# Cross-attention long convolution followed by a top-8 routed mixture of experts

A Trainium2 kernel in raw Bass, and a series of changes to it. Each change is traced through the code, then its result is given.

The first phase, `mix_and_route`, walks 74 steps in ten blocks of at most eight: PE transposes tiles through `ps0` and `ps1`, runs the Toeplitz convolution into `yps`, and the vector engine normalises, chooses experts and assigns list positions. Every eight token tiles form one routing round, in which `ranks` fills `ps1`, `assign` turns it into `place` and fills `toki`, and Pool scatters 64 indirect DMAs into `lists`. After `plan` has built a tile table, `feed_forward` walks 544 routed tiles, 64 shared tiles and 64 summing tiles with two slots each for `idx` and `xg`. Within a phase, engines are ordered by semaphores that count up from zero, with waits computed from the step, round, tile or expert number. On the vector engine itself, `link` increments `dve_seq` and waits for it between dependent instructions.

## The inputs

The reference program's inputs, by name, type and shape:

~~~text
x: float32 [16, 512, 1024]
ctx_2048: float32 [16, 512, 1024]
L0_xattn_ssm_kernel: float32 [64, 1024]
L0_xattn_D: float32 [64]
L0_ffn_router_w: float32 [1024, 32]
L0_ffn_router_bias: float32 [32]
L0_ffn_w_gate: float32 [32, 1024, 512]
L0_ffn_w_up: float32 [32, 1024, 512]
L0_ffn_w_down: float32 [32, 512, 1024]
L0_ffn_sw_gate: float32 [1024, 1024]
L0_ffn_sw_up: float32 [1024, 1024]
L0_ffn_sw_down: float32 [1024, 1024]
~~~

## The kernel

This version passes the check below. Parts that the changes do not touch are left out, as marked.

~~~python
import concourse.bass as bass
from concourse import mybir
from contextlib import ExitStack
F32 = mybir.dt.float32
F32R = mybir.dt.float32r
I32 = mybir.dt.int32
ALU = mybir.AluOpType
ACT = mybir.ActivationFunctionType
AXX = mybir.AxisListType.X
P = 128
B, CH, L = 16, 512, 1024
HD = 8
HEADS = CH // HD
PAIRS = HD * (HD + 1) // 2
LB = L // P
CG = 32
HPG = CG // HD
BT = P // CG
TPG = B // BT
NTOK = B * CH
NTILE = NTOK // P
NH = B // 2 * PAIRS
EPS = 1e-5
E, EG, GSZ, TKG, K = 32, 8, 4, 4, 8
I, SI = 512, 1024
SCALE = 2.5
RB = 8
LIST = NTOK
LROWS = LIST // P
EXPERT_TILES = NTOK * K // P + E
SH0 = EXPERT_TILES
SH1 = SH0 + NTILE
TILES = SH1 + NTILE
TCOLS = -(-TILES // P)
NE = E + SI // I
GU, DN = 4, 2
UNITS = GU + DN
C_ID, C_REV, C_TRI, C_ONE = 0, 128, 256, 384
C_GT = 512
C_EB = C_GT + EG * EG
C_TOK = C_EB + E
C_T = C_TOK + RB
C_EPS = C_T + TCOLS
C_N = C_EPS + 1
F_EXPERT, F_FIRST, F_ROW, F_START, F_END = range(5)
FIELDS = 5
# ... lines 47 to 62 left out
    def __init__(self, sem):
        self.sem, self.n = sem, 0
    def link(self, eng, ins):
        ins.then_inc(self.sem, 1)
        self.n += 1
        eng.wait_ge(self.sem, self.n)
    def restart(self, eng):
        eng.sem_clear(self.sem)
        self.n = 0
class Step:
    def __init__(self, block, u):
        self.block, self.u = block, u
    def n(self, k):
        return 8 * self.block + (self.u - k)
    def half(self, k):
        return 4 * self.block + (self.u - k) // 2
    def group(self, k):
        return 2 * self.block + (self.u - k) // 4
    def slot(self, k):
        return (self.u - k) % 2
    def quarter(self, k):
        return (self.u - k) % 4
    def gslot(self, k):
        return (self.u - k) // 4 % 2
    def on(self, k):
        return not isinstance(self.block, int) or 0 <= self.n(k) < 64
    def past(self, k):
        return self.n(k) if not isinstance(self.block, int) else min(max(self.n(k), 0), 64)
NORM, INS, TOEP, KVS, CONV, SECOND, OUT, ROUTE = 0, 1, 4, 4, 5, 6, 9, 10
LOOPED = (2, 8)
BLOCKS = 10
STEPS = 74
def walk(eng, step, chain=None):
    for block in range(LOOPED[0]):
        for u in range(8):
            step(Step(block, u))
    with eng.Fori(0, LOOPED[1] - LOOPED[0]) as turn:
        block = turn + LOOPED[0]
        if chain:
            chain.restart(eng)
        for u in range(8):
            step(Step(block, u))
    if chain:
        chain.restart(eng)
    for block in range(LOOPED[1], BLOCKS):
        for u in range(8):
            if 8 * block + u < STEPS:
                step(Step(block, u))
def wait(eng, sem, value):
    if not isinstance(value, int) or value > 0:
        eng.wait_ge(sem, value)
def settle(pool, turns):
    pool.sem_inc(turns, 1)
def channel_rows(t, group, quarter):
    v = t.rearrange("(q b) (g c) l -> g q c b l", b=BT, c=CG)
    return v[bass.ds(group, 1), quarter].rearrange("o c b l -> (o c) b l")
def batch_rows(t, group, batch):
    return t[batch, bass.ds(group * CG, CG), :]
def mix_and_route(nc, A, keep):
    x, ctx, kern, dvec, rw, bias = A["x"], A["ctx"], A["kern"], A["dvec"], A["rw"], A["bias"]
    kpad, x2d, xnd, lists = A["kpad"], A["x2d"], A["xnd"], A["lists"]
    es = ExitStack()
    with es:
        def sb(name, shape, dt=F32):
            return es.enter_context(nc.sbuf_tensor(name, shape, dt))
        def sem(name):
            return es.enter_context(nc.semaphore(name))
# ... lines 130 to 174 left out
        yps = [es.enter_context(nc.psum_tensor(f"yps{i}", [P, 2, 512], F32)) for i in range(2)]
        ps0 = es.enter_context(nc.psum_tensor("ps0", [P, 2 * 512], F32))
        ps1 = es.enter_context(nc.psum_tensor("ps1", [P, 2 * 512], F32))
        setup_ld, kp_zero, kp_ready = sem("setup_ld"), sem("kp_zero"), sem("kp_ready")
        kpad_st, lists_st = sem("kpad_st"), sem("lists_st")
        x_ld, c_ld = [sem(f"x_ld{i}") for i in range(2)], [sem(f"c_ld{i}") for i in range(2)]
        t_ld, r_ld = [sem(f"t_ld{i}") for i in range(2)], [sem(f"r_ld{i}") for i in range(2)]
        x2_st, xn_st = [sem(f"x2_st{i}") for i in range(2)], [sem(f"xn_st{i}") for i in range(2)]
# ... lines 183 to 185 left out
        xin_mm, xin_copied = sem("xin_mm"), sem("xin_copied")
        ctx_mm, ctx_copied = sem("ctx_mm"), sem("ctx_copied")
        kv_built, conv_done = sem("kv_built"), sem("conv_done")
        y_mm, y_copied = sem("y_mm"), sem("y_copied")
        first_half, second_half = sem("first_half"), sem("second_half")
        out_mm, out_added = sem("out_mm"), sem("out_added")
        x2T_mm, x2T_copied = sem("x2T_mm"), sem("x2T_copied")
        lg_mm, lg_copied, scored = sem("lg_mm"), sem("lg_copied"), sem("scored")
        chose, rank_mm, rank_used = sem("chose"), sem("rank_mm"), sem("rank_used")
        placed, listed = sem("placed"), sem("listed")
        dve_seq, pool_turns = sem("dve_seq"), sem("pool_turns")
        block = es.enter_context(nc.Block())
        @block.sync
        def _(sp):
            sp.dma_start(kp[:, P - 1:P - 1 + L], kern).then_inc(setup_ld, 16)
            sp.dma_start(sd_in[0:HEADS, 0:1], dvec.rearrange("(h o) -> h o", o=1)).then_inc(setup_ld, 16)
            sp.dma_start(con[:, :], A["con"]).then_inc(setup_ld, 16)
            sp.dma_start(rws[:, :, :], rw.rearrange("(k p) e -> p k e", p=P)).then_inc(setup_ld, 16)
            sp.dma_start(biasb[:, :], bias.rearrange("(o e) -> o e", o=1).to_broadcast([P, E]))\
                .then_inc(setup_ld, 16)
            sp.wait_ge(kp_zero, 2)
            sp.dma_start(lists[0:E * LIST, :].rearrange("(p n) o -> p (n o)", p=P), zero_i)\
                .then_inc(lists_st, 16)
            sp.dma_start(lists[E * LIST:, :].rearrange("(p n) o -> p (n o)", p=P),
                         A["tokens"].rearrange("(p n) o -> p (n o)", p=P)).then_inc(lists_st, 16)
            sp.wait_ge(kp_ready, 1)
            sp.dma_start(kpad, kp).then_inc(kpad_st, 16)
            sp.wait_ge(kpad_st, 16)
            def step(s):
                if s.on(NORM):
                    wait(sp, xin_mm, s.past(NORM + 1))
                    sp.dma_start(xin[s.slot(NORM)][:, :],
                                 channel_rows(x, s.group(NORM), s.quarter(NORM)))\
                        .then_inc(x_ld[s.slot(NORM)], 16)
                    wait(sp, ctx_mm, s.past(NORM + 1))
                    sp.dma_start(cin[s.slot(NORM)][:, :],
                                 channel_rows(ctx, s.group(NORM), s.quarter(NORM)))\
                        .then_inc(c_ld[s.slot(NORM)], 16)
                k = TOEP - 1
                if s.on(k):
                    wait(sp, toep_mm, s.past(k + 1))
                    src = bass.AP(tensor=kpad.tensor, offset=s.n(k) * (L + P),
                                  ap=[[1, P], [1, L]])
                    sp.dma_start(traw[s.slot(k)][:, :], src).then_inc(t_ld[s.slot(k)], 16)
                k = OUT - 1
                if s.on(k):
                    wait(sp, x2_st[s.slot(k)], 16 * s.half(k))
                    for b in range(BT):
                        sp.dma_start(xres[s.slot(k)][b * CG:(b + 1) * CG, :],
                                     batch_rows(x, s.group(k), s.quarter(k) * BT + b))\
                            .then_inc(r_ld[s.slot(k)], 16)
            walk(sp, step)
        @block.gpsimd
        def _(pool):
            def step(s):
                if s.on(OUT):
                    pool.wait_ge(normed2, s.n(OUT) + 1)
                    pool.dma_start(x2d[bass.ds(s.n(OUT) * P, P), :], xres[s.slot(OUT)][:, :])\
                        .then_inc(x2_st[s.slot(OUT)], 16)
                    pool.dma_start(xnd[bass.ds(s.n(OUT) * P, P), :], xn2[s.slot(OUT)][:, :])\
                        .then_inc(xn_st[s.slot(OUT)], 16)
                if routes(s, 2):
                    list_tokens(s.block - 2)
            def list_tokens(r):
                pool.wait_ge(placed, r + 1)
                settle(pool, pool_turns)
                for t in range(RB):
                    for k in range(K):
                        pool.indirect_dma_start(
                            out=lists, out_offset=bass.IndirectOffsetOnAxis(ap=place[:, t, k:k + 1], axis=0),
                            in_=toki[:, t:t + 1], in_offset=None).then_inc(listed, 16)
            pool.wait_ge(lists_st, 32)
            walk(pool, step)
            list_tokens(NTILE // RB - 1)
            pool.wait_ge(listed, 16 * NTILE * K)
            for i in range(2):
                pool.wait_ge(x2_st[i], 16 * NTILE // 2)
                pool.wait_ge(xn_st[i], 16 * NTILE // 2)
        @block.scalar
        def _(act):
            def copy_y(s, lb):
                if not s.on(CONV):
                    return
                n = s.n(CONV)
# ... lines 270 to 281 left out
            def step(s):
                if s.on(TOEP):
                    n = s.n(TOEP)
                    act.wait_ge(toep_mm, n + 1)
                    wait(act, conv_done, s.past(TOEP + 1) if isinstance(n, int) else n - 1)
                    act.activation(toep[s.slot(TOEP)][:, :], ps0[:, :], ACT.Copy).then_inc(toep_copied, 1)
                for lb in range(3):
# ... lines 289 to 299 left out
                if s.on(INS):
                    act.wait_ge(ctx_mm, s.n(INS) + 1)
                    if not isinstance(s.block, int) or s.group(INS) >= 2:
                        act.wait_ge(kv_built, HPG * (s.group(INS) - 1))
                    copy_tile(s, ps1, kT).then_inc(ctx_copied, 1)
# ... lines 305 to 324 left out
        def _(dve):
            seq = Chain(dve_seq)
            def link(ins):
                seq.link(dve, ins)
# ... lines 329 to 332 left out
            def times_queries(s, k, half):
# ... lines 334 to 337 left out
                R = LB * B // 2
                dve.wait_ge(y_copied, 8 * n + (4 if half == 0 else 8))
                if half == 0:
                    dve.wait_ge(xin_copied, TPG * (s.group(k) + 1))
# ... lines 342 to 351 left out
                dve.tensor_reduce(q, prod[:, :, :, :], AXX, ALU.add)\
                    .then_inc(second_half if half else first_half, 1)
                dve.wait_ge(second_half if half else first_half, n + 1)
            def step(s):
                if s.on(SECOND):
                    times_queries(s, SECOND, 1)
                if s.on(NORM):
                    n, xt = s.n(NORM), xin[s.slot(NORM)]
                    dve.wait_ge(x_ld[s.slot(NORM)], 16 * (s.half(NORM) + 1))
                    statistics(xt, st_in, mv_in).then_inc(var_in, 1)
                    dve.wait_ge(sqrt_in, n + 1)
# ... lines 363 to 380 left out
                if s.on(KVS):
                    n, h = s.n(KVS), s.quarter(KVS)
                    kk = kT[s.gslot(KVS)][:, :, HD * h:HD * h + HD]
                    dve.wait_ge(ctx_copied, TPG * (s.group(KVS) + 1))
                    wait(dve, conv_done, s.past(KVS + 1) if isinstance(n, int) else n - 1)
                    at = 0
                    for i in range(HD):
# ... lines 388 to 396 left out
            def choose(r):
# ... lines 398 to 400 left out
                two = sb_[:, :, :].rearrange("p t (g a c) -> p (t g) a c", a=2, c=2)
                dve.tensor_tensor(pm[:, :, 0:2], two[:, :, :, 0], two[:, :, :, 1], ALU.max)
                link(dve.tensor_tensor(pm[:, :, 2:4], two[:, :, :, 0], two[:, :, :, 1], ALU.min))
                g = gs[:, :, :].rearrange("p t g -> p (t g)")
                gb = gsel[:, :, :].rearrange("p t g -> p (t g)")
                dve.tensor_tensor(g, pm[:, :, 0], pm[:, :, 1], ALU.max)
                dve.tensor_tensor(gb, pm[:, :, 0], pm[:, :, 1], ALU.min)
                link(dve.tensor_tensor(pm[:, :, 2], pm[:, :, 2], pm[:, :, 3], ALU.max))
                link(dve.tensor_tensor(gb, gb, pm[:, :, 2], ALU.max))
                link(dve.tensor_tensor(g, g, gb, ALU.add))
                other = gs[:, :, :].rearrange("p t (o g) -> p t o g", o=1).to_broadcast([P, RB, EG, EG])
# ... lines 412 to 425 left out
                for t in range(RB):
                    last = dve.max(top[:, t, :], msk[:, t, :])
                link(last)
                for t in range(RB):
# ... lines 430 to 441 left out
            def assign(r):
                dve.wait_ge(rank_mm, r + 1)
                total = ps1[:, 512:512 + RB * E].rearrange("p (t e) -> p t e", e=E)
                link(dve.tensor_copy(runs[:, 0, :], cnt[:, :]))
                for t in range(RB):
                    link(dve.tensor_tensor(runs[:, t + 1, :], runs[:, t, :], total[:, t, :], ALU.add))
                dve.tensor_copy(cnt[:, :], runs[:, RB, :])
                link(dve.tensor_tensor(key[:, :, :], runs[:, 0:RB, :],
                                       ps1[:, 0:RB * E].rearrange("p (t e) -> p t e", e=E), ALU.add))
                dve.tensor_tensor(key[:, :, :], key[:, :, :],
                                  con[:, C_EB:C_EB + E].rearrange("p (o e) -> p o e", o=1)
                                  .to_broadcast([P, RB, E]), ALU.add).then_inc(rank_used, 1)
                dve.wait_ge(rank_used, r + 1)
                link(dve.scalar_tensor_tensor(out=key[:, :, :], in0=key[:, :, :], scalar=1.0,
                                              in1=chosen[:, :, :], op0=ALU.add, op1=ALU.mult))
                for t in range(RB):
                    last = dve.max(top[:, t, :], key[:, t, :])
                link(last)
                link(dve.tensor_tensor(wide, key[:, :, :].rearrange("p t (o e) -> p t o e", o=1)
                                       .to_broadcast([P, RB, K, E]),
                                       top[:, :, :].rearrange("p t (k o) -> p t k o", o=1)
                                       .to_broadcast([P, RB, K, E]), ALU.is_equal))
                link(dve.tensor_tensor(wide, wide, wn[:, :, :].rearrange("p t (o e) -> p t o e", o=1)
                                       .to_broadcast([P, RB, K, E]), ALU.mult))
                dve.tensor_reduce(wpick[:, bass.ds(r * RB, RB), :], wide, AXX, ALU.add)
                link(dve.tensor_scalar(vslot[:, bass.ds(r * RB, RB), :], top[:, :, :], -1.0, None, ALU.add))
                wait(dve, listed, 16 * RB * K * r)
                link(dve.tensor_scalar(place[:, :, :], top[:, :, :], -1.0, None, ALU.add))
                link(dve.tensor_copy(toki[:, :], tokf[:, :]))
                dve.tensor_scalar(tokf[:, :], tokf[:, :], float(RB * P), None, ALU.add)\
                    .then_inc(placed, 1)
            dve.memset(kp[:, 0:P - 1], 0.0).then_inc(kp_zero, 1)
            dve.memset(zero_i, 0).then_inc(kp_zero, 1)
            dve.memset(kp[:, P - 1 + L:P + L], 0.0)
            dve.memset(cnt[:, :], 0.0)
            dve.wait_ge(setup_ld, 80)
            link(dve.tensor_copy(tokf[:, :], con[:, C_TOK:C_TOK + RB]))
            dve.tensor_tensor(kp[:, P - 1:P], kp[:, P - 1:P], sd_in[0:HEADS, 0:1], ALU.add)\
                .then_inc(kp_ready, 1)
            dve.wait_ge(kp_ready, 1)
            dve.wait_ge(kpad_st, 16)
            dve.wait_ge(lists_st, 32)
            walk(dve, step, seq)
            assign(NTILE // RB - 1)
        @block.tensor
        def _(pe):
            def free0(s, toep_now=0, xin_now=0):
                wait(pe, toep_copied, s.past(TOEP) + toep_now)
                wait(pe, xin_copied, s.past(INS) + xin_now)
                wait(pe, x2T_copied, s.past(ROUTE))
            def free1(s, out_now=0, ctx_now=0, routed=0):
                wait(pe, out_added, s.past(OUT) + out_now)
                wait(pe, ctx_copied, s.past(INS) + ctx_now)
                wait(pe, lg_copied, s.past(ROUTE) + routed)
                done = s.block - 2 + (s.u > 2)
                wait(pe, rank_used, done if not isinstance(s.block, int) else max(done, 0))
            def conv(s, lb):
                if not s.on(CONV):
                    return
                n, sl = s.n(CONV), s.slot(CONV)
                if lb == 0:
                    pe.wait_ge(kv_built, n + 1)
                    pe.wait_ge(toep_copied, n + 1)
                m = 8 * n + lb
                wait(pe, y_copied, max(m - 1, 0) if isinstance(m, int) else m - 1)
                for d in range(lb + 1):
                    for half in range(2):
                        row = (lb - d) * B + half * B // 2
                        last = pe.matmul(yps[lb % 2][:, half, 0:NH], toep[sl][:, d * P:(d + 1) * P],
                                         kv[sl][:, row:row + B // 2, :],
                                         start=(d == 0), stop=(d == lb))
                last.then_inc(y_mm, 1)
                if lb == LB - 1:
                    pe.nop().then_inc(conv_done, 1)
            def step(s):
# ... lines 517 to 532 left out
                if s.on(INS):
                    pe.wait_ge(normed, s.n(INS) + 1)
                    free0(s, toep_now=int(s.on(TOEP)))
                    for m in range(LB):
                        last = pe.transpose(ps0[:, m * P:(m + 1) * P],
# ... lines 538 to 540 left out
                if s.on(INS):
                    pe.wait_ge(c_ld[s.slot(INS)], 16 * (s.half(INS) + 1))
                    free1(s, out_now=int(s.on(OUT)))
                    for m in range(LB):
                        last = pe.transpose(ps1[:, m * P:(m + 1) * P],
# ... lines 546 to 565 left out
            def ranks(s, r):
                pe.wait_ge(chose, r + 1)
                wait(pe, out_added, s.past(OUT) + int(s.on(OUT)))
                wait(pe, ctx_copied, s.past(INS) + int(s.on(INS)))
                wait(pe, lg_copied, s.past(ROUTE) + int(s.on(ROUTE)))
                m = chosen[:, :, :].rearrange("p t e -> p (t e)")
                pe.matmul(ps1[:, 0:RB * E], con[:, C_TRI:C_TRI + P], m, start=True, stop=True)
# ... lines 573 to 577 left out
def routes(s, u):
    return s.u == u and (not isinstance(s.block, int) or 2 <= s.block)
def plan(nc, A, keep):
    es = ExitStack()
    with es:
        def sb(name, shape, dt=F32):
            return es.enter_context(nc.sbuf_tensor(name, shape, dt))
# ... lines 585 to 603 left out
        seq_sem = es.enter_context(nc.semaphore("plan_seq"))
        tab_ready = es.enter_context(nc.semaphore("tab_ready"))
        tab_st = es.enter_context(nc.semaphore("tab_st"))
        tab_ld = es.enter_context(nc.semaphore("tab_ld"))
        block = es.enter_context(nc.Block())
        @block.sync
        def _(sp):
            sp.wait_ge(tab_ready, 1)
            sp.dma_start(A["tabd"].rearrange("(c p k) -> p c k", p=P, k=FIELDS), tab[:, :, :])\
                .then_inc(tab_st, 16)
            sp.wait_ge(tab_st, 16)
            sp.dma_start(table[:, :], A["tabd"].rearrange("(o n) -> o n", o=1)).then_inc(tab_ld, 16)
            sp.dma_start(fields[:, :, :].rearrange("p t k -> p (t k)"),
                         A["tabd"].rearrange("(o n) -> o n", o=1).to_broadcast([P, TCOLS * P * FIELDS]))\
                .then_inc(tab_ld, 16)
            sp.wait_ge(tab_ld, 32)
        @block.vector
        def _(dve):
            seq = Chain(seq_sem)
            def link(ins):
                seq.link(dve, ins)
# ... lines 625 to 629 left out
            link(dve.tensor_scalar(shift[:, :], cnt[:, :], float(-LIST), None, ALU.add))
            link(dve.tensor_scalar(nt[:, E - 1:E], tend[:, E - 2:E - 1], -1.0, float(SH0), ALU.mult, ALU.add))
            dve.memset(nt[:, E:E + 1], float(NTILE))
            dve.memset(tend[:, E - 1:E], float(SH0))
            link(dve.memset(tend[:, E:E + 1], float(SH1)))
            tn = con[:, C_T:C_T + TCOLS].rearrange("p (c o) -> p c o", o=1).to_broadcast([P, TCOLS, NE - 1])
# ... lines 636 to 667 left out
            link(dve.scalar_tensor_tensor(out=orow[:, :], in0=over[:, :], scalar=float(2 * NTOK * K),
                                          in1=rows[:, :], op0=ALU.mult, op1=ALU.add))
class Tile:
    def __init__(self, first, u=0, turn=0, shared=False, sums=False):
        self.first, self.u, self.turn, self.fixed = first, u, turn, isinstance(turn, int)
        self.shared, self.sums = shared, sums
    def n(self, k=0):
        return self.first + self.u + k + 2 * self.turn
    def slot(self, k=0):
        return (self.first + self.u + k) % 2
    def half(self, k=0):
        return (self.first + self.u + k) // 2 + self.turn
    def on(self, k=0):
        return not self.fixed or 0 <= self.n(k) < TILES
ROUTED_TURNS = SH0 // 2
SHARED_TURNS = NTILE // 2
SUM_TURNS = NTILE // 2 - 3
def walk_tiles(eng, tile, before_sums=None):
    tile(Tile(0))
    with eng.Fori(0, ROUTED_TURNS) as turn:
        for u in range(2):
            tile(Tile(1, u, turn))
    with eng.Fori(0, SHARED_TURNS) as turn:
        for u in range(2):
            tile(Tile(SH0 + 1, u, turn, shared=True))
    if before_sums:
        before_sums()
    tile(Tile(SH1 + 1, sums=True))
    with eng.Fori(0, SUM_TURNS) as turn:
        for u in range(2):
            tile(Tile(SH1 + 2, u, turn, sums=True))
    for t in range(SH1 + 2 + 2 * SUM_TURNS, TILES + 1):
        tile(Tile(t, sums=True))
def feed_forward(nc, A, keep):
    xnd, x2d, lists, yd, out = A["xnd"], A["x2d"], A["lists"], A["yd"], A["out"]
    shd = A["shd"]
    es = ExitStack()
    with es:
        def sb(name, shape, dt=F32):
            return es.enter_context(nc.sbuf_tensor(name, shape, dt))
        def sem(name):
            return es.enter_context(nc.semaphore(name))
# ... lines 710 to 712 left out
        KX, KH = L // P, I // P
# ... lines 714 to 727 left out
        gps = es.enter_context(nc.psum_tensor("gps", [P, 512], F32))
        ups = es.enter_context(nc.psum_tensor("ups", [P, 512], F32))
        xps = es.enter_context(nc.psum_tensor("xps", [P, 1024], F32))
        hps = es.enter_context(nc.psum_tensor("hps", [P, 512], F32))
        yps = es.enter_context(nc.psum_tensor("yps", [P, 1024], F32))
        w_ld = [sem(f"w_ld{q}") for q in range(UNITS)]
        hi_gu, lo_gu, hi_dn, lo_dn = sem("hi_gu"), sem("lo_gu"), sem("hi_dn"), sem("lo_dn")
        idx_ld = [sem(f"idx_ld{i}") for i in range(2)]
        x_ld = [sem(f"xg_ld{i}") for i in range(2)]
        y_st = [sem(f"y_st{i}") for i in range(2)]
        out_st = [sem(f"out_st{i}") for i in range(2)]
        acc_ld = [sem(f"acc_ld{i}") for i in range(2)]
        ysh_ld = [sem(f"ysh_ld{i}") for i in range(2)]
        pick_ld = [sem(f"pick_ld{k}") for k in range(K)]
        pool_turns = sem("pool_turns2")
        gidx_ready, yidx_ready = sem("gidx_ready"), sem("yidx_ready")
        gu_mm, xT_mm, down_mm, hT_mm = sem("gu_mm"), sem("xT_mm"), sem("down_mm"), sem("hT_mm")
        silu_done, h_done = sem("silu_done"), sem("h_done")
        x_hi, x_lo, h_hi, h_lo = sem("x_hi"), sem("x_lo"), sem("h_hi"), sem("h_lo")
        y_act, y_dve, pick_used, ysh_used = sem("y_act"), sem("y_dve"), sem("pick_used"), sem("ysh_used")
        block = es.enter_context(nc.Block())
        def entry(eng, t, what, most):
            return eng.value_load(table[0:1, bass.ds(t * FIELDS + what, 1)], min_val=0, max_val=most)
        def expert(eng, t):
            return 0 if isinstance(t, int) and t == 0 else entry(eng, t, F_EXPERT, NE - 1)
        @block.sync
        def _(sp):
            def load(e, gate, up, down):
                for q in range(GU):
                    wait(sp, lo_gu, GU * (e - 1) + q + 1 if not (isinstance(e, int) and e == 0) else 0)
                    for src, c in ((gate, 0), (up, I)):
                        sp.dma_start(raw[:, 2 * q:2 * q + 2, c:c + I],
                                     src[2 * q * P:(2 * q + 2) * P, :].rearrange("(k p) i -> p k i", p=P))\
                            .then_inc(w_ld[q], 16)
                for q in range(DN):
                    wait(sp, lo_dn, DN * (e - 1) + q + 1 if not (isinstance(e, int) and e == 0) else 0)
                    sp.dma_start(raw[:, KX + 2 * q:KX + 2 * q + 2, :],
                                 down[2 * q * P:(2 * q + 2) * P, :].rearrange("(k p) i -> p k i", p=P))\
                        .then_inc(w_ld[GU + q], 16)
            def routed(e):
                one = slice(e, e + 1) if isinstance(e, int) else bass.ds(e, 1)
                load(e, *(A[k][one].rearrange("o a b -> (o a) b") for k in ("w_gate", "w_up", "w_down")))
            routed(0)
            with sp.Fori(0, E - 1) as turn:
                routed(turn + 1)
            for s in range(NE - E):
                cols = slice(s * I, (s + 1) * I)
                load(E + s, A["sw_gate"][:, cols], A["sw_up"][:, cols], A["sw_down"][cols, :])
            sp.wait_ge(lo_dn, DN * NE)
            sp.wait_ge(y_st[0], 16 * SH1 // 2)
            sp.wait_ge(y_st[1], 16 * SH1 // 2)
            def fetch(half, i):
                n = 2 * half + i
                wait(sp, out_st[i], 16 * BT * half)
                sp.dma_start(acc[i], x2d[bass.ds(n * P, P), :]).then_inc(acc_ld[i], 16)
                wait(sp, ysh_used, n - 1 if not isinstance(n, int) else max(n - 1, 0))
                sp.dma_start(ysh[i], shd[bass.ds(n * P, P), :]).then_inc(ysh_ld[i], 16)
            for i in range(2):
                fetch(0, i)
            with sp.Fori(0, NTILE // 2 - 1) as turn:
                for i in range(2):
                    fetch(turn + 1, i)
        @block.gpsimd
        def _(pool):
            def load_list(t, slot, turns):
                row = entry(pool, t, F_ROW, (E + 1) * LROWS - 1)
                wait(pool, x_ld[slot], 16 * turns)
                pool.dma_start(idx[slot][:, :], lists[bass.ds(row * P, P), :]).then_inc(idx_ld[slot], 16)
            def gather(t, slot, turns):
                wait(pool, xT_mm, t - 1 if not isinstance(t, int) else max(t - 1, 0))
                pool.wait_ge(idx_ld[slot], 16 * (turns + 1))
                settle(pool, pool_turns)
                pool.indirect_dma_start(out=xg[slot][:, :], out_offset=None, in_=xnd,
                                        in_offset=bass.IndirectOffsetOnAxis(ap=idx[slot][:, 0:1], axis=0))\
                    .then_inc(x_ld[slot], 16)
            def fetch_picks(n, slot):
                wait(pool, pick_used, K * (n - 1) if not isinstance(n, int) else max(K * (n - 1), 0))
                pool.tensor_copy(gidx[slot][:, :], pick[:, bass.ds(n, 1), :].rearrange("p o k -> p (o k)"))\
                    .then_inc(gidx_ready, 1)
                pool.wait_ge(gidx_ready, n + 1)
                for k in range(K):
                    if not isinstance(n, int) or n > 0:
                        pool.wait_ge(pick_used, K * (n - 1) + k + 1)
                    settle(pool, pool_turns)
                    pool.indirect_dma_start(out=picked[k], out_offset=None, in_=yd,
                                            in_offset=bass.IndirectOffsetOnAxis(ap=gidx[slot][:, k:k + 1], axis=0))\
                        .then_inc(pick_ld[k], 16)
            def tile(c):
                if c.on(3):
                    load_list(c.n(3), c.slot(3), c.half(3))
                if c.on(2):
                    gather(c.n(2), c.slot(2), c.half(2))
                if c.sums:
                    n = c.n(-SH1)
                    if not c.fixed or n < NTILE:
                        fetch_picks(n, c.slot(-SH1))
                elif c.on(-1):
                    store(c, c.slot(-1))
            def store(c, i):
                if not c.shared:
                    wait(pool, y_st[i], 16 * c.half(-1))
                    pool.tensor_copy(yidx[i][:, :], orow[:, bass.ds(c.n(-1), 1)]).then_inc(yidx_ready, 1)
                    pool.wait_ge(yidx_ready, c.n())
                pool.wait_ge(y_act, c.n())
                pool.wait_ge(y_dve, c.n())
                settle(pool, pool_turns)
                if c.shared:
                    pool.dma_start(shd[bass.ds((c.n(-1) - SH0) * P, P), :], ysb[i][:, :]).then_inc(y_st[i], 16)
                else:
                    pool.indirect_dma_start(out=yd, in_=ysb[i][:, :], in_offset=None,
                                            out_offset=bass.IndirectOffsetOnAxis(ap=yidx[i][:, 0:1], axis=0),
                                            bounds_check=NTOK * K - 1, oob_is_err=False).then_inc(y_st[i], 16)
            def before_sums():
                pool.wait_ge(lo_dn, DN * NE)
                pool.wait_ge(y_st[0], 16 * SH1 // 2)
                pool.wait_ge(y_st[1], 16 * SH1 // 2)
                fetch_picks(0, 0)
            for t in range(3):
                if t == 2:
                    gather(0, 0, 0)
                    gather(1, 1, 0)
                load_list(t, t % 2, t // 2)
            walk_tiles(pool, tile, before_sums)
        @block.scalar
        def _(act):
            def split_gu(e):
                for q in range(GU):
                    act.wait_ge(w_ld[q], 32 * (e + 1))
                    act.activation(whi[:, 2 * q:2 * q + 2, :], raw[:, 2 * q:2 * q + 2, :], ACT.Copy)\
                        .then_inc(hi_gu, 1)
            def split_dn(e):
                for q in range(DN):
                    act.wait_ge(w_ld[GU + q], 16 * (e + 1))
                    act.activation(whi[:, KX + 2 * q:KX + 2 * q + 2, :], raw[:, KX + 2 * q:KX + 2 * q + 2, :],
                                   ACT.Copy).then_inc(hi_dn, 1)
            def x_high(t):
                act.wait_ge(xT_mm, t + 1)
                act.activation(xhi[:, :, :].rearrange("p k t -> p (k t)"), xps[:, :], ACT.Copy).then_inc(x_hi, 1)
            def tile(c):
                t = c.n()
                if c.on():
                    act.wait_ge(gu_mm, t + 1)
                    act.activation(sg[:, :], gps[:, :], ACT.Silu).then_inc(silu_done, 1)
                if c.on(1):
                    x_high(c.n(1))
                    if not c.sums:
                        with act.If(entry(act, c.n(1), F_FIRST, 1) == 1):
                            split_gu(entry(act, c.n(1), F_EXPERT, NE - 1))
                if c.on(-1) and not c.sums:
                    act.wait_ge(down_mm, t)
                    wait(act, y_st[c.slot(-1)], 16 * c.half(-1))
                    act.activation(ysb[c.slot(-1)][:, 0:512], yps[:, 0:512], ACT.Copy).then_inc(y_act, 1)
                if c.on():
                    act.wait_ge(hT_mm, t + 1)
                    act.activation(hhi[:, :, :].rearrange("p k t -> p (k t)"), hps[:, :], ACT.Copy).then_inc(h_hi, 1)
                if c.fixed and t == 0:
                    split_dn(0)
                elif not c.sums:
                    with act.If(entry(act, t, F_FIRST, 1) == 1):
                        e = entry(act, t, F_EXPERT, NE - 1)
                        act.wait_ge(down_mm, t)
                        split_dn(e)
                if c.sums:
                    store_sum(c)
            def store_sum(c):
                if c.fixed and c.n(-2 - SH1) < 0:
                    return
                n, i = c.n(-2 - SH1), c.slot(-2 - SH1)
                act.wait_ge(y_dve, c.n(-1))
                for b in range(BT):
                    dst = out[bass.ds(n % TPG * BT + b, 1), bass.ds(n // TPG * CG, CG), :]
                    act.dma_start(dst.rearrange("o c l -> (o c) l"), acc[i][b * CG:(b + 1) * CG, :])\
                        .then_inc(out_st[i], 16)
            split_gu(0)
            x_high(0)
            walk_tiles(act, tile)
            store_sum(Tile(TILES + 1, sums=True))
            for i in range(2):
                act.wait_ge(out_st[i], 16 * BT * NTILE // 2)
        @block.vector
        def _(dve):
            def low(dst, src, hi):
                return dve.tensor_tensor(dst, src, hi.bitcast(F32), ALU.subtract)
# ... lines 911 to 920 left out
            def x_low(t):
                dve.wait_ge(x_hi, t + 1)
                low(xlo[:, :, :].rearrange("p k t -> p (k t)"), xps[:, :],
                    xhi[:, :, :].rearrange("p k t -> p (k t)")).then_inc(x_lo, 1)
            def add_picks(n, i, half):
                dve.wait_ge(acc_ld[i], 16 * (half + 1))
                for k in range(K):
                    dve.wait_ge(pick_ld[k], 16 * (n + 1))
                    dve.scalar_tensor_tensor(
                        out=acc[i], in0=picked[k],
                        scalar=wpick[:, bass.ds(n, 1), k:k + 1].rearrange("p o k -> p (o k)"),
                        in1=acc[i], op0=ALU.mult, op1=ALU.add).then_inc(pick_used, 1)
                    dve.wait_ge(pick_used, K * n + k + 1)
                dve.wait_ge(ysh_ld[i], 16 * (half + 1))
                dve.tensor_tensor(acc[i], acc[i], ysh[i], ALU.add).then_inc(ysh_used, 1)
                dve.wait_ge(ysh_used, n + 1)
            def tile(c):
                t = c.n()
                if c.on():
                    dve.wait_ge(silu_done, t + 1)
                    wait(dve, hT_mm, t)
                    dve.tensor_tensor(hb[:, :], sg[:, :], ups[:, :], ALU.mult).then_inc(h_done, 1)
                if c.on(1):
                    x_low(c.n(1))
                    if not c.sums:
                        with dve.If(entry(dve, c.n(1), F_FIRST, 1) == 1):
                            split_gu(entry(dve, c.n(1), F_EXPERT, NE - 1))
                if c.sums:
                    n, i = c.n(-1 - SH1), c.slot(-1 - SH1)
                    add_picks(n, i, c.half(-1 - SH1))
                    dve.wait_ge(down_mm, t)
                    dve.tensor_tensor(acc[i], acc[i], yps[:, :], ALU.add).then_inc(y_dve, 1)
                elif c.on(-1):
                    dve.wait_ge(down_mm, t)
                    wait(dve, y_st[c.slot(-1)], 16 * c.half(-1))
                    dve.tensor_copy(ysb[c.slot(-1)][:, 512:1024], yps[:, 512:1024]).then_inc(y_dve, 1)
                if c.on():
                    dve.wait_ge(h_hi, t + 1)
                    low(hlo[:, :, :].rearrange("p k t -> p (k t)"), hps[:, :],
                        hhi[:, :, :].rearrange("p k t -> p (k t)")).then_inc(h_lo, 1)
                if c.fixed and t == 0:
                    split_dn(0)
                elif not c.sums:
                    with dve.If(entry(dve, t, F_FIRST, 1) == 1):
                        split_dn(entry(dve, t, F_EXPERT, NE - 1))
# ... lines 966 to 969 left out
        def _(pe):
            def three(hi, lo, chunk, outs, first, last_one):
                passes = ((hi, whi), (hi, wlo), (lo, whi))
                for n, (rows, w) in enumerate(passes):
                    for i, ps in enumerate(outs):
                        ins = pe.matmul(ps, rows, w[:, chunk, i * 512:(i + 1) * 512],
                                        start=first and n == 0, stop=last_one and n == 2)
                return ins
            def transpose_rows(t, slot, turns):
                pe.wait_ge(x_ld[slot], 16 * (turns + 1))
                for m in range(KX):
                    last = pe.transpose(xps[:, m * P:(m + 1) * P], xg[slot][:, m * P:(m + 1) * P], ident)
                last.then_inc(xT_mm, 1)
            def tile(c):
                t = c.n()
                if c.on():
                    e = expert(pe, t)
                    pe.wait_ge(x_lo, t + 1)
                    wait(pe, h_done, t)
                    for m in range(KX):
                        if m % 2 == 0:
                            pe.wait_ge(lo_gu, GU * e + m // 2 + 1)
                        last = three(xhi[:, m, :], xlo[:, m, :], m, (gps[:, :], ups[:, :]),
                                     m == 0, m == KX - 1)
                    last.then_inc(gu_mm, 1)
                if c.on(1):
                    transpose_rows(c.n(1), c.slot(1), c.half(1))
                if c.on(-1):
                    e = expert(pe, c.n(-1))
                    pe.wait_ge(h_lo, t)
                    if c.sums:
                        wait(pe, y_act, SH1)
                    else:
                        wait(pe, y_act, c.n(-1))
                    wait(pe, y_dve, c.n(-1))
                    for m in range(KH):
                        if m % 2 == 0:
                            pe.wait_ge(lo_dn, DN * e + m // 2 + 1)
                        last = three(hhi[:, m, :], hlo[:, m, :], KX + m,
                                     (yps[:, 0:512], yps[:, 512:1024]), m == 0, m == KH - 1)
                    last.then_inc(down_mm, 1)
                if c.on():
                    pe.wait_ge(h_done, t + 1)
                    for m in range(KH):
                        last = pe.transpose(hps[:, m * P:(m + 1) * P], hb[:, m * P:(m + 1) * P], ident)
                    last.then_inc(hT_mm, 1)
            transpose_rows(0, 0, 0)
            walk_tiles(pe, tile)
def program(nc, x, ctx, kern, dvec, rw, bias, w_gate, w_up, w_down, sw_gate, sw_up, sw_down,
            con_d, tokens, out):
    A = dict(x=x, ctx=ctx, kern=kern, dvec=dvec, rw=rw, bias=bias, w_gate=w_gate, w_up=w_up,
             w_down=w_down, sw_gate=sw_gate, sw_up=sw_up, sw_down=sw_down, con=con_d, tokens=tokens, out=out)
    A["kpad"] = nc.dram_tensor("kpad", (HEADS, L + P), F32).ap()
    A["x2d"] = nc.dram_tensor("x2d", (NTOK, L), F32).ap()
    A["xnd"] = nc.dram_tensor("xnd", (NTOK, L), F32).ap()
    A["lists"] = nc.dram_tensor("lists", ((E + 1) * LIST, 1), I32).ap()
    A["yd"] = nc.dram_tensor("yd", (NTOK * K, L), F32).ap()
    A["shd"] = nc.dram_tensor("shd", (NTOK, L), F32).ap()
    A["tabd"] = nc.dram_tensor("tabd", (TCOLS * P * FIELDS,), I32).ap()
    with ExitStack() as es:
        def sb(name, shape, dt=F32):
            return es.enter_context(nc.sbuf_tensor(name, shape, dt))
# ... lines 1032 to 1039 left out
_INS = ["x", "ctx_2048", "L0_xattn_ssm_kernel", "L0_xattn_D", "L0_ffn_router_w", "L0_ffn_router_bias",
        "L0_ffn_w_gate", "L0_ffn_w_up", "L0_ffn_w_down", "L0_ffn_sw_gate", "L0_ffn_sw_up", "L0_ffn_sw_down"]
def kernel(**inputs):
# ... lines 1043 to 1048 left out
    for name, a in [(n, inputs[n]) for n in _INS] + [("con", con), ("tokens", tokens)]:
        a = _np.ascontiguousarray(a)
        arrays[f"in_{name}_dram"] = a
        args.append(nc.dram_tensor(f"in_{name}_dram", a.shape, mybir.dt.from_np(a.dtype),
                                   kind="ExternalInput").ap())
    args.append(nc.dram_tensor("out_dram", (B, CH, L), F32, kind="ExternalOutput").ap())
# ... lines 1055 to 1057 left out
~~~

## The check

Each version is built for the chip and then run in the instruction-level simulator with its race detector on. The run must end, and the outputs must be finite and agree with the reference within bounds. A version can fail by a data race (a PSUM bank conflict among them), a semaphore race, a deadlock, NaN or inf, wrong values, a read of memory that it has not written, or a refusal by the build. The simulator fills memory that was never written with NaN and refuses most reads of bytes that still belong to an earlier tile.

## Change 1, to the kernel above

~~~diff
--- before.py
+++ after.py
@@ -192,7 +192,7 @@
         x2T_mm, x2T_copied = sem("x2T_mm"), sem("x2T_copied")
         lg_mm, lg_copied, scored = sem("lg_mm"), sem("lg_copied"), sem("scored")
         chose, rank_mm, rank_used = sem("chose"), sem("rank_mm"), sem("rank_used")
-        placed, listed = sem("placed"), sem("listed")
+        placed, listed, place_free = sem("placed"), sem("listed"), sem("place_free")
         dve_seq, pool_turns = sem("dve_seq"), sem("pool_turns")
         block = es.enter_context(nc.Block())
         @block.sync
@@ -254,10 +254,12 @@
                         pool.indirect_dma_start(
                             out=lists, out_offset=bass.IndirectOffsetOnAxis(ap=place[:, t, k:k + 1], axis=0),
                             in_=toki[:, t:t + 1], in_offset=None).then_inc(listed, 16)
+                pool.wait_ge(listed, 16 * RB * K * (r + 1))
+                pool.sem_inc(place_free, 1)
+            pool.sem_inc(place_free, 1)
             pool.wait_ge(lists_st, 32)
             walk(pool, step)
             list_tokens(NTILE // RB - 1)
-            pool.wait_ge(listed, 16 * NTILE * K)
             for i in range(2):
                 pool.wait_ge(x2_st[i], 16 * NTILE // 2)
                 pool.wait_ge(xn_st[i], 16 * NTILE // 2)
@@ -451,7 +453,7 @@
                 dve.tensor_tensor(key[:, :, :], key[:, :, :],
                                   con[:, C_EB:C_EB + E].rearrange("p (o e) -> p o e", o=1)
                                   .to_broadcast([P, RB, E]), ALU.add).then_inc(rank_used, 1)
-                dve.wait_ge(rank_used, r + 1)
+                dve.wait_ge(rank_used, r + 2)
                 link(dve.scalar_tensor_tensor(out=key[:, :, :], in0=key[:, :, :], scalar=1.0,
                                               in1=chosen[:, :, :], op0=ALU.add, op1=ALU.mult))
                 for t in range(RB):
@@ -465,11 +467,12 @@
                                        .to_broadcast([P, RB, K, E]), ALU.mult))
                 dve.tensor_reduce(wpick[:, bass.ds(r * RB, RB), :], wide, AXX, ALU.add)
                 link(dve.tensor_scalar(vslot[:, bass.ds(r * RB, RB), :], top[:, :, :], -1.0, None, ALU.add))
-                wait(dve, listed, 16 * RB * K * r)
+                dve.wait_ge(place_free, r + 1)
                 link(dve.tensor_scalar(place[:, :, :], top[:, :, :], -1.0, None, ALU.add))
                 link(dve.tensor_copy(toki[:, :], tokf[:, :]))
                 dve.tensor_scalar(tokf[:, :], tokf[:, :], float(RB * P), None, ALU.add)\
                     .then_inc(placed, 1)
+            dve.sem_inc(rank_used, 1)
             dve.memset(kp[:, 0:P - 1], 0.0).then_inc(kp_zero, 1)
             dve.memset(zero_i, 0).then_inc(kp_zero, 1)
             dve.memset(kp[:, P - 1 + L:P + L], 0.0)
@@ -494,7 +497,7 @@
                 wait(pe, ctx_copied, s.past(INS) + ctx_now)
                 wait(pe, lg_copied, s.past(ROUTE) + routed)
                 done = s.block - 2 + (s.u > 2)
-                wait(pe, rank_used, done if not isinstance(s.block, int) else max(done, 0))
+                pe.wait_ge(rank_used, 1 + (done if not isinstance(s.block, int) else max(done, 0)))
             def conv(s, lb):
                 if not s.on(CONV):
                     return
@@ -679,14 +682,16 @@
         return (self.first + self.u + k) // 2 + self.turn
     def on(self, k=0):
         return not self.fixed or 0 <= self.n(k) < TILES
-ROUTED_TURNS = SH0 // 2
+PEELED = 3
+ROUTED_TURNS = (SH0 + 1 - PEELED) // 2
 SHARED_TURNS = NTILE // 2
 SUM_TURNS = NTILE // 2 - 3
 def walk_tiles(eng, tile, before_sums=None):
-    tile(Tile(0))
+    for t in range(PEELED):
+        tile(Tile(t))
     with eng.Fori(0, ROUTED_TURNS) as turn:
         for u in range(2):
-            tile(Tile(1, u, turn))
+            tile(Tile(PEELED, u, turn))
     with eng.Fori(0, SHARED_TURNS) as turn:
         for u in range(2):
             tile(Tile(SH0 + 1, u, turn, shared=True))
~~~

The change adds a `place_free` semaphore that paces `assign` against `list_tokens`, gives `rank_used` one initial increment with shifted waits, and runs the first `PEELED` tiles outside the routed loop. Two things are to be checked: whether every wait on `rank_used` and `place_free` counts the initial increment, and whether `walk_tiles` still visits each tile once with the right `slot`, `half` and semaphore counts.

`rank_used` gets 1 from `dve.sem_inc(rank_used, 1)`, ahead of `dve.wait_ge(setup_ld, 80)`, and 1 from each round's second add into `key`. It reaches r + 2 when that add completes, which is what `assign` asks. `free1` asks 1 while `done` is 0 or less, and 2 at block 2, u = 3, after round 0. `place_free` gets 1 from Pool at the start and 1 per `list_tokens`, behind `listed` at 1024 * (r + 1), which only DMAs already issued must supply. `assign` asks r + 1, so round 1 needs round 0's 64 DMAs landed. The last round's 8192 equals the removed final wait. Every wait counts the initial increment.

`walk_tiles` runs tiles 0, 1 and 2, then (544 + 1 - 3) // 2 = 271 turns of two from 3, ending at 544; shared tiles begin at 545. First 3 has the parity of first 1, so `slot` is kept, and `half` is still n // 2. In tiles 1 and 2 `half(-1)` is 0 and the `y_st` waits fall away; tile 3 asks 16. Tile 1 loads list 4 and gathers tile 3, directly after the earlier ones.

Verdict: it passes the check.

Result: the version passed the check.

## Change 2, to the kernel above

~~~diff
--- before.py
+++ after.py
@@ -111,8 +111,6 @@
 def wait(eng, sem, value):
     if not isinstance(value, int) or value > 0:
         eng.wait_ge(sem, value)
-def settle(pool, turns):
-    pool.sem_inc(turns, 1)
 def channel_rows(t, group, quarter):
     v = t.rearrange("(q b) (g c) l -> g q c b l", b=BT, c=CG)
     return v[bass.ds(group, 1), quarter].rearrange("o c b l -> (o c) b l")
@@ -193,7 +191,7 @@
         lg_mm, lg_copied, scored = sem("lg_mm"), sem("lg_copied"), sem("scored")
         chose, rank_mm, rank_used = sem("chose"), sem("rank_mm"), sem("rank_used")
         placed, listed = sem("placed"), sem("listed")
-        dve_seq, pool_turns = sem("dve_seq"), sem("pool_turns")
+        dve_seq = sem("dve_seq")
         block = es.enter_context(nc.Block())
         @block.sync
         def _(sp):
@@ -248,7 +246,7 @@
                     list_tokens(s.block - 2)
             def list_tokens(r):
                 pool.wait_ge(placed, r + 1)
-                settle(pool, pool_turns)
+                pool.wait_ge(placed, 1)
                 for t in range(RB):
                     for k in range(K):
                         pool.indirect_dma_start(
@@ -792,23 +790,24 @@
             def load_list(t, slot, turns):
                 row = entry(pool, t, F_ROW, (E + 1) * LROWS - 1)
                 wait(pool, x_ld[slot], 16 * turns)
+                wait(pool, x_ld[slot], 16 if not isinstance(turns, int) else 0)
                 pool.dma_start(idx[slot][:, :], lists[bass.ds(row * P, P), :]).then_inc(idx_ld[slot], 16)
             def gather(t, slot, turns):
                 wait(pool, xT_mm, t - 1 if not isinstance(t, int) else max(t - 1, 0))
                 pool.wait_ge(idx_ld[slot], 16 * (turns + 1))
-                settle(pool, pool_turns)
+                pool.wait_ge(idx_ld[slot], 16)
                 pool.indirect_dma_start(out=xg[slot][:, :], out_offset=None, in_=xnd,
                                         in_offset=bass.IndirectOffsetOnAxis(ap=idx[slot][:, 0:1], axis=0))\
                     .then_inc(x_ld[slot], 16)
             def fetch_picks(n, slot):
                 wait(pool, pick_used, K * (n - 1) if not isinstance(n, int) else max(K * (n - 1), 0))
+                wait(pool, pick_used, 0 if isinstance(n, int) else 1)
                 pool.tensor_copy(gidx[slot][:, :], pick[:, bass.ds(n, 1), :].rearrange("p o k -> p (o k)"))\
                     .then_inc(gidx_ready, 1)
                 pool.wait_ge(gidx_ready, n + 1)
                 for k in range(K):
-                    if not isinstance(n, int) or n > 0:
-                        pool.wait_ge(pick_used, K * (n - 1) + k + 1)
-                    settle(pool, pool_turns)
+                    wait(pool, pick_used, K * (n - 1) + k + 1 if not isinstance(n, int) else max(K * (n - 1) + k + 1, 0) if n else 0)
+                    wait(pool, gidx_ready, 1)
                     pool.indirect_dma_start(out=picked[k], out_offset=None, in_=yd,
                                             in_offset=bass.IndirectOffsetOnAxis(ap=gidx[slot][:, k:k + 1], axis=0))\
                         .then_inc(pick_ld[k], 16)
@@ -830,7 +829,7 @@
                     pool.wait_ge(yidx_ready, c.n())
                 pool.wait_ge(y_act, c.n())
                 pool.wait_ge(y_dve, c.n())
-                settle(pool, pool_turns)
+                pool.wait_ge(y_dve, 1)
                 if c.shared:
                     pool.dma_start(shd[bass.ds((c.n(-1) - SH0) * P, P), :], ysb[i][:, :]).then_inc(y_st[i], 16)
                 else:
~~~

The change deletes `settle`, puts a second wait on a semaphore at each place that called it, and rewrites the `pick_used` waits of `fetch_picks`. Two things are to be checked: whether each Pool DMA that followed `settle` starts only after `place`, `toki`, `idx`, `gidx`, `yidx` or `ysb` is complete, and whether the rewritten waits free each `picked[k]` at the right count for every `n`.

`settle` did nothing but `pool.sem_inc(turns, 1)`, and no printed line waits on `pool_turns`. In `list_tokens` the wait for `placed` at r + 1 stays; `placed` rises on the `tokf` add that follows the linked writes of `place` and `toki`. `gather` keeps `idx_ld[slot]` at 16 * (turns + 1), a full 16 per load of that slot. `fetch_picks` keeps `gidx_ready` at n + 1, and `store` keeps `yidx_ready`, `y_act` and `y_dve` at `c.n()`. The added waits ask 1 or 16 of a semaphore just waited on for at least that much. In `load_list` a register `turns` is at least 2, so 32 has been reached. Each DMA starts behind its complete inputs, and no added wait can block.

For a register n the wait is `K * (n - 1) + k + 1`, with n from 2, so the added wait for 1 follows one for at least 8. For integers, n = 0 gives 0 and is skipped, n = 1 gives k + 1, and 60 to 63 give the same formula. `add_picks` increments `pick_used` once per read of `picked[k]`, so that count marks the read of n - 1 complete.

Verdict: it passes the check.

Result: the version passed the check.

## Change 3, on top of change 1

~~~diff
--- before.py
+++ after.py
@@ -497,7 +497,7 @@
                 wait(pe, ctx_copied, s.past(INS) + ctx_now)
                 wait(pe, lg_copied, s.past(ROUTE) + routed)
                 done = s.block - 2 + (s.u > 2)
-                pe.wait_ge(rank_used, 1 + (done if not isinstance(s.block, int) else max(done, 0)))
+                wait(pe, rank_used, done if not isinstance(s.block, int) else max(done, 0))
             def conv(s, lb):
                 if not s.on(CONV):
                     return
~~~

The change makes the `rank_used` wait in `free1` use `done` in place of `1 + done`, while the initial increment of `rank_used` stays. Two things are to be checked: whether `free1` holds each PE write of `ps1` until `assign` has finished reading the round there, and whether `ranks` writes `ps1` for a round only after the former round's `assign` has read its totals.

`rank_used` is 1 from `dve.sem_inc(rank_used, 1)` and becomes 2 only when round 0's second add into `key` completes. At block 2, u = 3, `done = s.block - 2 + (s.u > 2)` is 1, and `wait(pe, rank_used, done ...)` is met by the initial increment alone. The other waits of `free1` count `out_added`, `ctx_copied` and `lg_copied`, not the reads of `assign`. Meanwhile the vector engine passes through eight linked adds on `total` and only then reads `ps1[:, 0:RB * E]`.

`ps1` holds 1024 fp32 per partition, two 2 KiB banks. The 128-column transposes behind `free1` start in the first bank, the one holding `ps1[:, 0:RB * E]`, on all partitions. So PE can write that bank while `assign` of round 0 reads it. The Trainium skill's PSUM page says that two engines on one bank and quadrant collide and that colliding reads mostly get wrong data.

`ranks` waits on `chose` at r + 1, which the diff leaves alone. The unordered write at block 2 precedes round 1, so `ps1` is already in conflict there.

Verdict: it fails with a data race.

Result: the version failed with a data race.

~~~text
PsumBankConflict: PSUM bank conflict (core 0): PE WRITE(ps1) and the earlier DVE READ(ps1) both use PSUM bank 6, partitions 0-31, and nothing orders them: the earlier instruction is DVE instruction #762 and engine PE is only synchronized with DVE instructions through #751. Two engines may not access one 2048-byte PSUM bank within the same 32-partition quadrant at the same time, reads included and whether or not their bytes overlap (here partitions 0-127 on DVE and 0-127 on PE): the bank is one single-ported RAM per partition and the hardware does not arbitrate. On trn2 the NEFF runs to completion and NRT reports TRAINIUM_NC_ERROR_TYPE_PSUM_COLLISION (NRT_EXEC_COMPLETED_WITH_ERR, code 1004), a colliding read can return corrupted data and a colliding Activation or DVE write is mostly dropped; measured for every pairing of a PE write, an Activation read or write and a DVE read or write in one block, clean across quadrants and across banks. Order the two with a semaphore wait, or put them on different banks. (neuron-cc's scheduler fences such pairs, in a pass concourse does not run; Tile serializes the accesses to each PSUM bank.)
[cut]
~~~

## Change 4, on top of change 1

~~~diff
--- before.py
+++ after.py
@@ -453,7 +453,7 @@
                 dve.tensor_tensor(key[:, :, :], key[:, :, :],
                                   con[:, C_EB:C_EB + E].rearrange("p (o e) -> p o e", o=1)
                                   .to_broadcast([P, RB, E]), ALU.add).then_inc(rank_used, 1)
-                dve.wait_ge(rank_used, r + 2)
+                dve.wait_ge(rank_used, r + 1)
                 link(dve.scalar_tensor_tensor(out=key[:, :, :], in0=key[:, :, :], scalar=1.0,
                                               in1=chosen[:, :, :], op0=ALU.add, op1=ALU.mult))
                 for t in range(RB):
~~~

The change lowers the vector engine's wait on `rank_used` in `assign` from `r + 2` to `r + 1`, while the initial increment of that semaphore stays. Two things are to be checked: whether the wait holds `scalar_tensor_tensor` until the preceding add into `key` of the same round is complete, and whether the `1 + done` wait in `free1` still protects the `ps1` reads of `assign`.

The second add into `key` of round r carries `.then_inc(rank_used, 1)`. Before it completes, `rank_used` holds the 1 of `dve.sem_inc(rank_used, 1)` plus r former rounds, that is r + 1. The line after it, `dve.wait_ge(rank_used, r + 1)`, asks for exactly that value. In round 0 it asks 1, present since before setup. Nothing else stands between the add and `scalar_tensor_tensor`, which reads `key[:, :, :]` as `in0`; the last `link` was on the first add, which feeds this one. Both cover 256 columns of the same buffer. The Trainium skill's VectorE page says that program order and the drain are no data-visibility fence for such a pair, so the wait no longer holds the reader.

`free1` still asks `1 + done`. At block 2, u = 3 that is 2, the initial increment and round 0's add. That add follows the linked reads of `total` and of `ps1[:, 0:RB * E]`, so `ps1` stays protected. The fault lies in `assign` alone: the read of `key` is unordered against its write, already in round 0.

Verdict: it fails with a data race.

Result: the version failed with a data race.

~~~text
RaceCondition: Single-core race (core 0)
READ(key) without proper synchronization with prior op WRITE(key) which is DVE instruction #763, but this READ is only synchronized with DVE instructions through #762.
Prior Instruction I-3500 : DVE TensorTensor wait:S[dve_seq]>=47 out=[dt.float32@key_set:[[256, 128], [1, 256]]] in=[dt.float32@key_set:[[256, 128], [1, 256]], dt.float32@con_sb_set+576:[[623, 128], [0, 8], [1, 32]]] op=AluOpType.add  update:S[rank_used]++1
[cut]
~~~
